# A change to a kernel

A Trainium2 kernel in raw Bass. Each change is traced through the code before it is run; then its result is given, and at the end why.

## The reference

~~~python
import numpy as np
import jax
import jax.numpy as jnp
def _softmax(x, axis=-1):
    return jax.nn.softmax(x, axis=axis)
def _gelu(x):
    return jax.nn.gelu(x, approximate=True)
def _silu(x):
    return jax.nn.silu(x)
def _sigmoid(x):
    return jax.nn.sigmoid(x)
def _layernorm(x, axis=-1, eps=1e-05):
    m = jnp.mean(x, axis=axis, keepdims=True)
    v = jnp.var(x, axis=axis, keepdims=True)
    return (x - m) / jnp.sqrt(v + eps)
def _scatter_add(tgt, idx, src, axis=0):
    return tgt.at[idx].add(src)
def _segment_sum(src, seg, n):
    return jax.ops.segment_sum(src, seg, n)
kernel_name = 'mk_prb_d1_jaxref_r4_09bffb'
def setup_inputs(seed: int=0):
    np.random.seed(seed)
    _w = jnp.asarray
    def _L0_attn_setup():
        import jax, jax.numpy as jnp
        import numpy as np
        import math
        N_EMBD = 512
        N_HEADS = 16
        HEAD_DIM = N_EMBD // N_HEADS
        CTX = 512
        def alibi_bias(seq_len: int, n_heads: int) -> jnp.ndarray:
            i = jnp.arange(seq_len)[:, None]
            j = jnp.arange(seq_len)[None, :]
            pos = jnp.where(j <= i, (j - i).astype(jnp.float32), 0.0)
            slopes = 2.0 ** (-8.0 / jnp.arange(1, n_heads + 1, dtype=jnp.float32))
            return slopes[:, None, None] * pos[None, :, :]
        def causal_mask(seq_len: int) -> jnp.ndarray:
            i = jnp.arange(seq_len)[:, None]
            j = jnp.arange(seq_len)[None, :]
            return jnp.where(j > i, -jnp.inf, 0.0).astype(jnp.float32)
        key = jax.random.key(seed)
        k_x, k_qkv, k_o = jax.random.split(key, 3)
        scale = 1.0 / math.sqrt(N_EMBD)
        x = jax.random.normal(k_x, (2, CTX, N_EMBD), dtype=jnp.float32)
        W_qkv = jax.random.normal(k_qkv, (N_EMBD, 3 * N_EMBD), dtype=jnp.float32) * scale
        W_o = jax.random.normal(k_o, (N_EMBD, N_EMBD), dtype=jnp.float32) * scale
        return {'x': x, 'W_qkv': W_qkv, 'W_o': W_o}
    _L0_attn_in = _L0_attn_setup()
    def _L0_ffn_setup():
        import jax, jax.numpy as jnp
        import numpy as np
        B, S, H, E = (4, 512, 512, 8)
        key = jax.random.key(seed)
        k_x, k_wg, k_w, k_b = jax.random.split(key, 4)
        x = jax.random.normal(k_x, (B, S, H), dtype=jnp.float32)
        wg = jax.random.normal(k_wg, (H, E), dtype=jnp.float32) * (1.0 / np.sqrt(H))
        W = jax.random.normal(k_w, (E, H, H), dtype=jnp.float32) * (1.0 / np.sqrt(H))
        b = jax.random.normal(k_b, (E, H), dtype=jnp.float32) * 0.01
        return {'x': x, 'wg': wg, 'W': W, 'b': b}
    _L0_ffn_in = _L0_ffn_setup()
    _d = {'L0_attn_x': _L0_attn_in['x'], 'L0_attn_W_qkv': _L0_attn_in['W_qkv'], 'L0_attn_W_o': _L0_attn_in['W_o'], 'L0_ffn_wg': _L0_ffn_in['wg'], 'L0_ffn_W': _L0_ffn_in['W'], 'L0_ffn_b': _L0_ffn_in['b']}
    _x0 = _d['L0_attn_x']
    _d['L0_attn_x'] = jax.random.normal(jax.random.fold_in(jax.random.key(seed), 1), (2, 2048, 512), dtype=_x0.dtype)
    del _x0
    return _d
def reference(L0_attn_x, L0_attn_W_qkv, L0_attn_W_o, L0_ffn_wg, L0_ffn_W, L0_ffn_b):
    def _L0_attn_ref(x, W_qkv, W_o):
        import jax, jax.numpy as jnp
        import numpy as np
        import math
        N_EMBD = 512
        N_HEADS = 16
        HEAD_DIM = N_EMBD // N_HEADS
        CTX = 512
        def alibi_bias(seq_len: int, n_heads: int) -> jnp.ndarray:
            i = jnp.arange(seq_len)[:, None]
            j = jnp.arange(seq_len)[None, :]
            pos = jnp.where(j <= i, (j - i).astype(jnp.float32), 0.0)
            slopes = 2.0 ** (-8.0 / jnp.arange(1, n_heads + 1, dtype=jnp.float32))
            return slopes[:, None, None] * pos[None, :, :]
        def causal_mask(seq_len: int) -> jnp.ndarray:
            i = jnp.arange(seq_len)[:, None]
            j = jnp.arange(seq_len)[None, :]
            return jnp.where(j > i, -jnp.inf, 0.0).astype(jnp.float32)
        bsz, seq_len, n_embd = x.shape
        qkv = jnp.einsum('bsd,de->bse', x, W_qkv)
        q, k, v = jnp.split(qkv, 3, axis=-1)
        def to_heads(t):
            return t.reshape(bsz, seq_len, N_HEADS, HEAD_DIM).transpose(0, 2, 1, 3)
        q, k, v = (to_heads(q), to_heads(k), to_heads(v))
        attn = jnp.einsum('bhqd,bhkd->bhqk', q, k) / math.sqrt(HEAD_DIM)
        attn = attn + alibi_bias(seq_len, N_HEADS)[None] + causal_mask(seq_len)[None, None]
        attn = jax.nn.softmax(attn, axis=-1)
        y = jnp.einsum('bhqk,bhkd->bhqd', attn, v)
        y = y.transpose(0, 2, 1, 3).reshape(bsz, seq_len, n_embd)
        return jnp.einsum('bsd,de->bse', y, W_o)
    def _L0_ffn_ref(x, wg, W, b):
        import jax, jax.numpy as jnp
        import numpy as np
        B, S, H, E = (4, 512, 512, 8)
        Bv, Sv, Hv = x.shape
        Ev = W.shape[0]
        xt = x.reshape(-1, Hv)
        logits = xt @ wg
        probs = jax.nn.softmax(logits, axis=-1)
        idx = jnp.argmax(probs, axis=-1)
        gate = jnp.take_along_axis(probs, idx[:, None], axis=1)
        onehot = jax.nn.one_hot(idx, Ev, dtype=x.dtype)
        expert_out = jnp.einsum('nh,eoh->neo', xt, W) + b[None, :, :]
        combine = onehot * gate
        out = jnp.einsum('ne,neo->no', combine, expert_out)
        return out.reshape(Bv, Sv, Hv)
    x = L0_attn_x
    xn = _layernorm(x, axis=-1)
    x = x + _L0_attn_ref(xn, L0_attn_W_qkv, L0_attn_W_o) + _L0_ffn_ref(xn, L0_ffn_wg, L0_ffn_W, L0_ffn_b)
    return x
_drawn_inputs = setup_inputs
def setup_inputs(seed=0):
    import zlib
    import numpy as np
    out = dict(_drawn_inputs(seed))
    spreads = {}
    factors = {'L0_ffn_b': 8.0}
    for name, (base, spread) in spreads.items():
        noise = np.random.default_rng([zlib.crc32(name.encode()), seed]).standard_normal(out[name].shape)
        drawn = base * np.exp(spread * noise) if base else spread * noise
        out[name] = jnp.asarray(drawn.astype(out[name].dtype))
    for name, factor in factors.items():
        out[name] = (out[name] * factor).astype(out[name].dtype)
    return out
~~~

## The kernel

This version passes the check below. Parts that the changes do not touch are left out, as marked.

~~~python
from contextlib import ExitStack
import numpy as np
import concourse.bass as bass
from concourse import mybir
from concourse.alu_op_type import AluOpType as ALU
F32 = mybir.dt.float32
F32R = mybir.dt.float32r
BF16 = mybir.dt.bfloat16
I32 = mybir.dt.int32
ACT = mybir.ActivationFunctionType
AX = mybir.AxisListType
P = 128
B, S, D = 2, 2048, 512
H, DH = 16, 32
E = 8
N = B * S
CH = 512
NCH = N // CH
TPC = CH // P
NT = N // P
KC = D // P
HG = P // DH
G = B * H // HG
GB = H // HG
QT = S // P
QC = S // CH
SLOT_TILES = NT + E - 1
Y_BUFS = 2
EPS = 1e-5
NEG = -1e30
LOWEST = -3e38
SCALE = float(np.float32(1.0) / np.sqrt(np.float32(DH)))
SLOPES = [float(np.float32(2.0) ** (np.float32(-8.0) / np.float32(i))) for i in range(1, H + 1)]
ROW_ALIBI = 3 * DH
# ... lines 35 to 40 stand in the diff
NMU = len(MAX_UNITS)
NSU = NR * HG
S_BANKS, M_BANKS, P_SLOTS = 3, 3, 4
PAIR_OF = {}
for _r, (_c, _jb) in enumerate(ROUNDS):
    if _jb < TPC * _c:
# ... lines 47 to 52 stand in the diff
def spread(events, rounds):
    n = len(rounds)
    return {r: events[len(events) * k // n:len(events) * (k + 1) // n] for k, r in enumerate(rounds)}
def units_of(dg, *chunks):
    return [(dg, UNIT, u) for c in chunks for u in OF_CHUNK[c]]
def plan(parts, chains):
    out = [[] for _ in range(NR)]
# ... lines 60 to 67 left out
RATE = NMU // NR
STREAM = units_of(1, *range(QC))
EARLY = STREAM[:RATE * (NR - AHEAD)]
LATE = [(0, UNIT, u) for _, _, u in STREAM[RATE * (NR - AHEAD):]]
PLAN_MID = plan([spread(LATE, range(0, AHEAD)), spread(EARLY, range(AHEAD, NR))],
# ... lines 73 to 75 left out
PLAN_FIRST = plan([spread(units_of(0, 2), range(0, 9)), spread(units_of(0, 3), range(9, 21)),
                   spread(units_of(1, 0, 1, 2), range(21, NR - 2)), spread(EARLY[OF_CHUNK[3][0]:], range(NR - 2, NR))],
                  [(0, 1, 0), (0, 2, 9), (0, 3, 21), (1, 0, 24), (1, 1, 30), (1, 2, NR - 2)])
def max_banks(this, before, ahead):
# ... lines 80 to 82 left out
    for k, e in enumerate(mine):
        bank = (len(mine) - 1 - k) % M_BANKS
        last = None
# ... lines 86 to 96 left out
def plan_of(g, last):
    if last:
        return PLAN_LAST, BANKS_LAST
    if isinstance(g, int) and g == 0:
        return PLAN_FIRST, BANKS_FIRST
    return PLAN_MID, BANKS_MID
LEAVE_AT = {(LAST_ROUND[c] + 2) % NR: ((LAST_ROUND[c] + 2) // NR, c) for c in range(QC)}
# ... lines 104 to 111 stand in the diff
    if not isinstance(count, int) or count > 0:
        eng.wait_ge(sem, count)
def earlier_user(u, ring, per_group):
# ... lines 115 to 117 left out
def prenorm_alibi_attention_plus_top1_experts(nc, x, w_qkv, w_o, w_g, w_e, b_e, out):
# ... lines 119 to 121 left out
    m.q_hi_d = nc.dram_tensor("q_hi_d", [G, P, S], F32).ap()
    m.q_lo_d = nc.dram_tensor("q_lo_d", [G, P, S], F32).ap()
    m.k_hi_d = nc.dram_tensor("k_hi_d", [G, P, S], F32).ap()
    m.k_lo_d = nc.dram_tensor("k_lo_d", [G, P, S], F32).ap()
    m.v_d = nc.dram_tensor("v_d", [N, D], F32).ap()
    m.xn_d = nc.dram_tensor("xn_d", [N, D], F32).ap()
    m.y_d = nc.dram_tensor("y_d", [G, P, S], F32).ap()
    m.slot_token_d = nc.dram_tensor("slot_token_d", [SLOT_TILES * P, 1], I32).ap()
# ... lines 130 to 142 stand in the diff
        m.tile_expert = sb("tile_expert", [1, SLOT_TILES + 1], I32)
        project_and_route(nc, m)
        with ExitStack() as c:
            with nc.sbuf_tensor("w_nat", [P, 2, E, KC, D], F32) as m.w_nat:
                pass
            m.q_aug = c.enter_context(nc.sbuf_tensor("q_aug", [P, 2, HG, S], F32R))
            m.k_aug = c.enter_context(nc.sbuf_tensor("k_aug", [P, 2, HG, S], F32R))
# ... lines 150 to 156 left out
def project_and_route(nc, m):
# ... lines 158 to 164 left out
    with ExitStack() as c:
        sb = lambda n, s, d: c.enter_context(nc.sbuf_tensor(n, s, d))
        pb = lambda n, s, d: c.enter_context(nc.psum_tensor(n, s, d))
        sem = lambda n: c.enter_context(nc.semaphore(n))
# ... lines 169 to 201 left out
        sk = sb("sk", [P, KEYS], F32)
        sk_hi = sb("sk_hi", [P, KEYS], F32R)
        sk_lo = sb("sk_lo", [P, KEYS], F32R)
# ... lines 205 to 210 stand in the diff
        probs = sb("probs", [P, NT, E], F32)
        cand = sb("cand", [P, NT, E], F32)
        hot = sb("hot", [P, NT, E], F32)
        hot_bf = sb("hot_bf", [P, NT, E], BF16)
        totals = sb("totals", [P, NT, E], F32)
        run = [sb("run0", [P, NT, E], F32), sb("run1", [P, NT, E], F32)]
        place = sb("place", [P, NT, E], F32)
        col = sb("col", [P, NT], F32)
        rcp = sb("rcp", [P, NT], F32)
        slot = sb("slot_of_token", [P, NT], I32)
        slot_row = sb("slot_row", [P, NT], I32)
        slot_tile = sb("slot_tile", [P, NT], I32)
        rank_i = sb("rank_i", [P, E], I32)
        rank_f = sb("rank_f", [P, E], F32)
        full_i = sb("full_i", [P, NT], I32)
        full_f = sb("full_f", [P, NT], F32)
        tile_i = sb("tile_i", [P, SLOT_TILES], I32)
        tile_f = sb("tile_f", [P, SLOT_TILES], F32)
        more_than = sb("more_than", [P, E, NT], F32)
# ... lines 230 to 239 left out
        log_ps = pb("log_ps", [P, NT, 2 * E], F32)
        rank_ps, total_ps = (trans_ps[:, b, 0:NT * E].rearrange("p (n e) -> p n e", e=E) for b in (0, 1))
# ... lines 242 to 249 left out
        lo_stored = [sem(f"lo_stored{i}") for i in range(BANKS)]
        v_stored = [sem("v_stored0"), sem("v_stored1")]
        w_loaded, wg_loaded = [sem(f"w_loaded{k}") for k in range(KC)], sem("wg_loaded")
# ... lines 253 to 258 stand in the diff
            sem("counted"))
        def chunk_pairs(eng, body):
            body(0, 0, True)
# ... lines 262 to 267 left out
        with nc.Block() as block:
            @block.sync
            def _(sp):
# ... lines 271 to 280 left out
                def body(i, half, more):
                    ch = 2 * i + half
                    batch, cc = i // (QC // 2), (i % (QC // 2)) * 2 + half
                    sp.wait_ge(xn_done, (ch + 1) * TPC)
                    sp.dma_start(xn_c[ch], xn[:, half]).then_inc(xn_stored[half], 16)
                    if not isinstance(i, int) or i < NCH // 2 - 1:
# ... lines 287 to 300 left out
                for s in v_stored:
                    sp.wait_ge(s, 16 * NCH * TPC // 2)
                for s in xn_stored:
# ... lines 304 to 319 stand in the diff
                    nc.gpsimd.memset(cols_row[0:1, 0, here], SLOPES[h]).then_inc(cols_set, 1)
                    nc.gpsimd.memset(cols_row[0:1, 1, here], float(h * S)).then_inc(cols_set, 1)
                pool.wait_ge(cols_set, 2 * H)
                pool.dma_start(slope_col[:, 0:1], cols_row[0:1, 0, :]).then_inc(cols_loaded, 16)
# ... lines 324 to 329 stand in the diff
                nc.gpsimd.iota(full_i[:], [[P, NT]], base=0, channel_multiplier=0).then_inc(made, 1)
                nc.gpsimd.iota(tile_i[:], [[1, SLOT_TILES]], base=0, channel_multiplier=0).then_inc(made, 1)
                pool.wait_ge(made, 5)
                nc.gpsimd.affine_select(out=tri[:], in_=tri[:], compare_op=ALU.is_gt, fill=0.0, base=0,
                                        pattern=[[1, P]], channel_multiplier=-1).then_inc(made, 1)
                nc.gpsimd.iota(key_i[:], [[1, KEYS]], base=0, channel_multiplier=KEYS).then_inc(tables, 1)
# ... lines 336 to 338 left out
                pool.wait_ge(cols_loaded, 32)
                nc.gpsimd.tensor_scalar(key_f[:], key_all[:], passed_col[:, 0:1], None, ALU.subtract).then_inc(tables, 1)
                pool.wait_ge(tables, 3)
# ... lines 342 to 347 stand in the diff
                for r in range(2 * QC):
                    for c in range(QC):
                        fill = one_f if c == r // 2 else zero_f
                        pool.dma_start(m.q_rows_d[r, :, c * CH:(c + 1) * CH], fill[0:HG, 0:CH]).then_inc(rows_stored, 16)
                for c in range(QC):
# ... lines 353 to 362 left out
                    pool.wait_ge(tables, t + 4)
                    pool.dma_start(k_row[2 * c], sk_hi[:].bitcast(F32)).then_inc(alibi_stored, 16)
                    pool.dma_start(k_row[2 * c + 1], sk_lo[:].bitcast(F32)).then_inc(alibi_stored, 16)
# ... lines 366 to 372 stand in the diff
                def norm(ch, i, half):
                    for a in range(TPC):
                        if isinstance(ch, int) and ch == 0 and a < TPC - 1:
                            dve.wait_ge(x_first[a], 16)
                        elif a == TPC - 1 or not (isinstance(ch, int) and ch == 0):
# ... lines 378 to 381 left out
                    nc.vector.tensor_tensor(mean2[:], stats[:, :, 1], stats[:, :, 4], ALU.add).then_inc(var_done, 1)
                    nc.vector.tensor_tensor(diff[:], stats[:, :, 1], stats[:, :, 4], ALU.subtract).then_inc(var_done, 1)
                    nc.vector.tensor_tensor(spread[:], stats[:, :, 2], stats[:, :, 5], ALU.add).then_inc(var_done, 1)
# ... lines 385 to 388 left out
                    nc.vector.tensor_scalar(between[:], diff_sq[:], 0.25, EPS, ALU.mult, ALU.add).then_inc(var_done, 1)
                    dve.wait_ge(var_done, v + 6)
                    nc.vector.scalar_tensor_tensor(var_eps[:], spread[:], 1.0 / D, between[:], ALU.mult,
                                                   ALU.add).then_inc(var_done, 1)
# ... lines 393 to 399 left out
                    nc.vector.tensor_scalar(factor[:], near_one[:], -0.5, 1.5, ALU.mult, ALU.add).then_inc(var_done, 1)
# ... lines 401 to 413 left out
                steps = [0]
                def step(ins):
                    steps[0] += 1
                    ins.then_inc(step_done, 1)
                    dve.wait_ge(step_done, steps[0])
# ... lines 419 to 430 left out
                def gates():
                    dve.wait_ge(exp_done, 1)
# ... lines 433 to 514 left out
            def _(act):
# ... lines 516 to 522 left out
                def body(i, half, more):
# ... lines 524 to 529 left out
                    for e in range(NQK):
                        if e == AHEAD and more:
                            high_parts(ch + 1, 1 - half)
                        if not more and e == 3:
                            act.wait_ge(shifted, 1)
                            nc.scalar.activation(ex[:], lg[:], ACT.Exp).then_inc(exp_done, 1)
# ... lines 536 to 599 left out
def attend(nc, m):
    with ExitStack() as c:
        sb = lambda n, s, d: c.enter_context(nc.sbuf_tensor(n, s, d))
        pb = lambda n, s, d: c.enter_context(nc.psum_tensor(n, s, d))
        sem = lambda n: c.enter_context(nc.semaphore(n))
        q_aug, k_aug = m.q_aug, m.k_aug
        v_sb = sb("v_sb", [P, 2, QT, P], F32)
        probs = sb("probs_sb", [P, P_SLOTS, HG, CH], F32)
        pair_sum = sb("pair_sum", [P, 2, HG, CH], F32)
        part_max = sb("part_max", [P, QT * HG, QC], F32)
        neg_max = sb("neg_max", [P, P], F32)
        max_hi = sb("max_hi", [HG * TPC, 2, P], F32R)
        max_lo = sb("max_lo", [HG * TPC, 2, P], F32R)
        acc_sb = sb("acc_sb", [P, 2, 2, CH], F32)
        y_sb, den_sb = acc_sb[:, :, 0], acc_sb[:, :, 1]
        den_fold = sb("den_fold", [P, CH // DH], F32)
        score_ps = pb("score_ps", [P, S_BANKS, CH], F32)
# ... lines 617 to 619 left out
        aug_loaded = [sem("aug_loaded0"), sem("aug_loaded1")]
        first_loaded = [sem(f"first_loaded{cc}") for cc in range(QC - 1)]
# ... lines 622 to 627 left out
        scored, exp_done, pv_done, pair_added, pair_used = (
            sem("scored"), sem("probs_ready"), sem("pv_done"), sem("pair_added"), sem("pair_used"))
        experts_loaded = sem("experts_loaded")
# ... lines 631 to 638 stand in the diff
            for g in range(1, G - 1):
                step(g, g % 2, False, False)
            step(G - 1, 1, False, True)
        def base(eng, g, per_group):
            if isinstance(g, int):
                return g * per_group
            r = eng.alloc_register(f"base{nc.next_id()}")
            eng.reg_mov(r, g * per_group)
            return eng.snap(r, min_val=2 * per_group, max_val=G * per_group)
        with nc.Block() as block:
            @block.sync
            def _(sp):
                def load_qk(g, half, here, loaded):
                    gb = g % GB
                    for part, (kk, qq) in enumerate(((m.k_hi_d, m.q_hi_d), (m.k_lo_d, m.q_hi_d), (m.k_hi_d, m.q_lo_d))):
                        rows = slice(part * DH, (part + 1) * DH)
                        for aug, d in ((k_aug, kk), (q_aug, qq)):
                            sp.dma_start(aug[rows, half, :, here].bitcast(F32),
                                         d[g].rearrange("(h d) n -> d h n", d=DH)[:, :, here]).then_inc(loaded, 16)
# ... lines 658 to 663 stand in the diff
                        for cc in range(QC - 1):
                            load_qk(g, half, slice(cc * CH, (cc + 1) * CH), first_loaded[cc])
                    else:
                        load_qk(g, half, slice(0, S), aug_loaded[half])
# ... lines 668 to 670 left out
                    if isinstance(g, int) and g == 0:
                        load_qk(g, half, slice(S - CH, S), aug_loaded[half])
                def max_rows(g, cc, half):
                    n, here = g * QC + cc, slice(cc * CH, (cc + 1) * CH)
                    sp.wait_ge(max_lo_done, n + 1)
                    for row, part in ((ROW_MAX, max_hi), (ROW_MAX + 1, max_lo)):
                        for hh in range(HG):
                            sp.dma_start(q_aug[row:row + 1, half, hh, here].bitcast(F32),
                                         part[hh * TPC:(hh + 1) * TPC, cc % 2].bitcast(F32)).then_inc(max_rows_loaded[cc % 2], 16)
                def y_out(g, cc):
                    sp.wait_ge(y_done, g * QC + cc + 1)
                    sp.dma_start(m.y_d[g, :, cc * CH:(cc + 1) * CH], y_sb[:, cc % 2]).then_inc(y_stored[cc % 2], 16)
                def step(g, half, first, last):
                    if first:
# ... lines 685 to 687 left out
                    else:
                        sp.wait_ge(pv_done, g * NR)
# ... lines 690 to 719 left out
                for s in y_stored:
                    sp.wait_ge(s, 16 * G * QC // 2)
                sp.wait_ge(experts_loaded, 16 * E)
            @block.gpsimd
            def _(pool):
                nc.gpsimd.iota(token[:], [[P, NT]], base=0, channel_multiplier=1).then_inc(token_made, 1)
                pool.wait_ge(token_made, 1)
                def place_tokens(k):
                    for t in range(k * SCATTERS, (k + 1) * SCATTERS):
                        pool.indirect_dma_start(m.slot_token_d, bass.IndirectOffsetOnAxis(ap=m.slot_cell[:, t:t + 1], axis=0),
                                                token[:, t:t + 1], None).then_inc(tokens_stored, 16)
                def normalise(g, cc):
                    n = g * QC + cc
# ... lines 733 to 757 stand in the diff
            @block.vector
            def _(dve):
                nc.vector.memset(neg_max[:], 0.0).then_inc(max_blank, 1)
                dve.wait_ge(max_blank, 1)
                part = part_max[:].rearrange("p (h i) k -> p h i k", h=HG)
                def take_max(u, bank, units):
                    i, kc, hh = MAX_UNITS[u]
                    w = min(CH, (i + 1) * P - kc * CH)
                    dve.wait_ge(max_scored, units + (u + 1))
                    if kc == i // TPC:
                        nc.vector.tensor_tensor_reduce(max_ps[:, bank, 0:w], max_ps[:, bank, 0:w], m.mask_row[:, CH - w:CH],
                                                       1.0, LOWEST, ALU.add, ALU.max,
                                                       part_max[:, hh * QT + i, kc:kc + 1]).then_inc(max_taken, 1)
                    else:
                        nc.vector.tensor_reduce(part_max[:, hh * QT + i, kc:kc + 1], max_ps[:, bank, 0:w], AX.X,
                                                ALU.max).then_inc(max_taken, 1)
                def fold(g, cc, units):
                    n = g * QC + cc
                    dve.wait_ge(max_taken, units + (OF_CHUNK[cc][-1] + 1))
                    wait_past(dve, max_turned, n)
                    nc.vector.tensor_reduce(neg_max[:, 0:HG * TPC].rearrange("p (h i) -> p h i", h=HG),
                                            part[:, :, cc * TPC:(cc + 1) * TPC, 0:cc + 1], AX.X, ALU.max,
                                            negate=True).then_inc(neg_done, 1)
                def low_rows(g, cc, bank):
                    dve.wait_ge(max_hi_done, g * QC + cc + 1)
# ... lines 783 to 792 left out
                def invert(g, cc, k):
                    n = g * QC + cc
                    if k == 0:
                        dve.wait_ge(pv_done, g * NR + LAST_ROUND[cc] + 1)
                        wait_past(dve, y_done, n - 1)
                        nc.vector.transpose(den_sb[:, cc % 2], den_ps).then_inc(inverted, 1)
                    elif k == 1:
                        dve.wait_ge(inverted, n * INVERT_STEPS + 1)
                        nc.vector.reciprocal(den_fold[:], den_sb[:, cc % 2].rearrange("p (s d) -> p s d", d=DH)[:, :, 0]).then_inc(
                            inverted, 1)
                    else:
                        dve.wait_ge(inverted, n * INVERT_STEPS + 2)
                        nc.vector.transpose(den_sb[:, cc % 2].rearrange("p (s d) -> p s d", d=DH),
                                            den_fold[:].unsqueeze(2).to_broadcast([P, CH // DH, DH])).then_inc(inverted, 1)
                def step(g, half, first, last):
                    events, banks = plan_of(g, last)
                    units = base(dve, g, NMU), None if last else base(dve, g + 1, NMU)
                    for r in range(NR):
                        maxima(events[r], banks, g, units)
                        if r in INVERT_AT:
                            back, cc, k = INVERT_AT[r]
# ... lines 814 to 820 left out
            def _(act):
                def maxima(events, banks, g):
                    for dg, kind, n in events:
                        if kind == SPLIT:
                            act.wait_ge(max_turned, (g + dg) * QC + n + 1)
                            wait_past(act, max_rows_loaded[n % 2], MAX_ROWS * ((g + dg) * (QC // 2) + n // 2))
                            nc.scalar.activation(max_hi[:, n % 2], max_ps[0:HG * TPC, banks[dg, TURN, n][0], 0:P],
                                                 ACT.Copy).then_inc(max_hi_done, 1)
                def leave(g, cc):
                    act.wait_ge(pv_done, g * NR + LAST_ROUND[cc] + 1)
                    wait_past(act, y_stored[cc % 2], 16 * (g * (QC // 2) + cc // 2))
                    nc.scalar.activation(y_sb[:, cc % 2], y_ps, ACT.Copy).then_inc(accs_left, 1)
                def step(g, half, first, last):
                    events, banks = plan_of(g, last)
                    units, rounds, adds = base(act, g, NSU), base(act, g, NR), base(act, g, NPAIR * HG)
                    for r, (cc, jb) in enumerate(ROUNDS):
                        maxima(events[r], banks, g)
                        off = max(0, jb - TPC * cc) * P
                        back, e = earlier_user(r, P_SLOTS, NR)
                        if not (first and back):
                            act.wait_ge(pv_done, rounds + (e + 1 - back * NR))
                            if e in PAIR_OF:
                                act.wait_ge(pair_added, adds + ((PAIR_OF[e] + 1 - back * NPAIR) * HG))
                        for hh in range(HG):
                            act.wait_ge(scored, units + (r * HG + hh + 1))
                            nc.scalar.activation(probs[:, r % P_SLOTS, hh, off:CH],
                                                 score_ps[:, (r * HG + hh) % S_BANKS, off:CH],
                                                 ACT.Exp).then_inc(exp_done, 1)
                        if r in LEAVE_AT:
                            back, done = LEAVE_AT[r]
                            if not (first and back):
                                leave(g - back, done)
                maxima(PLAN_BEFORE[0], BANKS_BEFORE, 0)
                groups(act, step)
                leave(G - 1, QC - 1)
            @block.tensor
            def _(pe):
                def bank_free(event, g, taken):
                    if event:
# ... lines 860 to 862 left out
                        else:
                            pe.wait_ge(max_lo_done, (g + dg) * QC + n + 1)
                def max_unit(half, u, bank):
                    i, kc, hh = MAX_UNITS[u]
                    w = min(CH, (i + 1) * P - kc * CH)
                    nc.tensor.matmul(max_ps[:, bank, 0:w], q_aug[0:ROW_MAX, half, hh, i * P:(i + 1) * P],
                                     k_aug[0:ROW_MAX, half, hh, kc * CH:kc * CH + w], start=True, stop=True).then_inc(max_scored, 1)
# ... lines 870 to 880 stand in the diff
                            max_unit((half + dg) % 2, n, bank)
                        else:
                            pe.wait_ge(neg_done, (g + dg) * QC + n + 1)
                            nc.tensor.transpose(max_ps[:, bank, 0:P], neg_max[:], m.ident[:]).then_inc(max_turned, 1)
# ... lines 885 to 901 stand in the diff
                        last = nc.tensor.matmul(den_ps[hh * DH:(hh + 1) * DH, :], m.ones[:], pair_sum[:, p % 2, hh],
                                                start=start, stop=False)
                    last.then_inc(pair_used, 1)
                def probs_of(g, r, exps):
                    cc, jb = ROUNDS[r]
# ... lines 907 to 913 stand in the diff
                    cc, jb = ROUNDS[r]
                    off = max(0, jb - TPC * cc) * P
                    probs_of(g, r, exps)
                    if r - 2 in PAIR_LAST.values():
                        pair_product(PAIR_OF[r - 2], ROUNDS[r - 2] == (cc, 1), adds)
                    if r not in PAIR_OF:
                        for hh in range(HG):
                            nc.tensor.matmul(den_ps[hh * DH:(hh + 1) * DH, off:CH], m.ones[:],
                                             probs[:, r % P_SLOTS, hh, off:CH], start=jb == 0, stop=r == LAST_ROUND[cc])
                def value_products(g, half, r, exps):
                    cc, jb = ROUNDS[r]
                    off = max(0, jb - TPC * cc) * P
                    if not has_row_sums(r):
                        probs_of(g, r, exps)
                    for hh in range(HG):
                        last = nc.tensor.matmul(y_ps[hh * DH:(hh + 1) * DH, off:CH],
                                                v_sb[:, half, jb, hh * DH:(hh + 1) * DH],
                                                probs[:, r % P_SLOTS, hh, off:CH], start=jb == 0, stop=r == LAST_ROUND[cc])
# ... lines 932 to 938 stand in the diff
                    plan, banks = plan_of(g, last)
                    for r0 in range(0, NR + 2, 2):
                        for r in (r0, r0 + 1) if r0 < NR else ():
                            events = [e for e in plan[r] if e[1] in (UNIT, TURN)]
                            if ROUNDS[r][1] == 0:
                                cc = ROUNDS[r][0]
                                pe.wait_ge(max_rows_loaded[cc % 2], MAX_ROWS * (g * (QC // 2) + cc // 2 + 1))
                            for hh in range(HG):
                                score_unit(half, r, hh, first, exps)
                                maxima(events[len(events) * hh // HG:len(events) * (hh + 1) // HG], banks, g, half, taken)
                        for r in (r0 - 2, r0 - 1) if r0 else ():
# ... lines 950 to 956 stand in the diff
def run_experts(nc, m):
    with ExitStack() as c:
        sb = lambda n, s, d: c.enter_context(nc.sbuf_tensor(n, s, d))
        pb = lambda n, s, d: c.enter_context(nc.psum_tensor(n, s, d))
        sem = lambda n: c.enter_context(nc.semaphore(n))
        wT_hi, wT_lo = (t[:].rearrange("p a h n -> p (a h n)").rearrange("p (e k d) -> p e k d", e=E, k=KC)
                        for t in (m.q_aug, m.k_aug))
# ... lines 964 to 966 left out
        rows = sb("rows", [P, 2, D], F32)
# ... lines 968 to 992 left out
        with nc.Block() as block:
# ... lines 994 to 1043 left out
            def _(dve):
# ... lines 1045 to 1055 left out
                def body(j, i, half, more):
# ... lines 1057 to 1061 left out
                    nc.vector.tensor_tensor(y_rows[:, half], prod_ps[:, half], bias_all[:, e], ALU.add).then_inc(y_done, 1)
# ... lines 1063 to 1102 left out
def combine(nc, m):
    BUFS = 4
    with ExitStack() as c:
        sb = lambda n, s, d: c.enter_context(nc.sbuf_tensor(n, s, d))
        pb = lambda n, s, d: c.enter_context(nc.psum_tensor(n, s, d))
        sem = lambda n: c.enter_context(nc.semaphore(n))
# ... lines 1109 to 1121 left out
        with nc.Block() as block:
# ... lines 1123 to 1161 left out
            def _(dve):
# ... lines 1163 to 1168 left out
                for ch in range(NCH):
                    dve.wait_ge(x_loaded[ch % BUFS], 16 * (ch // BUFS + 1))
                    for a in range(TPC):
# ... lines 1172 to 1176 left out
                        nc.vector.tensor_tensor(r_sb[:, a], attn_ps[:, n % (2 * TPC)], x_sb[:, ch % BUFS, a], ALU.add).then_inc(added, 1)
                        dve.wait_ge(added, n + 1)
                        nc.vector.scalar_tensor_tensor(o_sb[:, ch % 2, a], e_sb[:, ch % BUFS, a],
                                                       m.gate[:, bass.ds(n, 1)], r_sb[:, a],
                                                       ALU.mult, ALU.add).then_inc(out_done, 1)
# ... lines 1182 to 1209 left out
~~~

## The check

Each version is built for the chip and then run in the instruction-level simulator with its race detector on. The run must end, and the outputs must be finite and agree with the reference within bounds. A version can fail by a data race, a semaphore race, a deadlock, NaN or inf, wrong values, a read of memory that it has not written, or a refusal by the build. The simulator fills memory that was never written with NaN and refuses most reads of bytes that still belong to an earlier tile.

## Change 1, to the kernel above

~~~diff
--- before.py
+++ after.py
@@ -35,6 +35,10 @@
 ROW_MAX = ROW_ALIBI + 2 * QC
 ROWS = ROW_MAX + 2
 AUG_ROWS = ROWS - ROW_ALIBI
+SUB = DH
+STEPS = CH // SUB
+DIAG_ROWS = ROWS + STEPS
+MASKED = -2.0 ** 100
 ROUNDS = [(c, jb) for c in range(QC) for jb in range(TPC * (c + 1))]
 NR = len(ROUNDS)
 MAX_UNITS = [(i, kc, hh) for i in range(QT) for kc in range(i // TPC + 1) for hh in range(HG)]
@@ -47,6 +51,8 @@
         PAIR_OF[_r] = len(PAIR_OF) // 2
 NPAIR = len(PAIR_OF) // 2
 PAIR_LAST = {p: r for r, p in PAIR_OF.items()}
+DIAG_OF = {r: n for n, r in enumerate(r for r in range(NR) if r not in PAIR_OF)}
+NDIAG = len(DIAG_OF)
 LAST_ROUND = [max(r for r, (cc, _) in enumerate(ROUNDS) if cc == c) for c in range(QC)]
 UNIT, FOLD, TURN, SPLIT = "unit", "fold", "turn", "split"
 OF_CHUNK = [[u for u, (i, _, _) in enumerate(MAX_UNITS) if i // TPC == c] for c in range(QC)]
@@ -104,8 +110,9 @@
 INVERT_STEPS = 3
 INVERT_AT = {(LAST_ROUND[c] + 2 + k) % NR: ((LAST_ROUND[c] + 2 + k) // NR, c, k)
              for c in range(QC) for k in range(INVERT_STEPS)}
-Y_BEFORE_PAIR = {min([p for p in range(NPAIR) if PAIR_LAST[p] > (LAST_ROUND[c] + 2 + INVERT_STEPS) % NR] or [NPAIR]):
-                 ((LAST_ROUND[c] + 2 + INVERT_STEPS) // NR, c) for c in range(QC)}
+SUMMED_OR_CLEARED = sorted([*PAIR_LAST.values(), *DIAG_OF])
+Y_BEFORE_ROUND = {min(r for r in SUMMED_OR_CLEARED if r > (LAST_ROUND[c] + 2 + INVERT_STEPS) % NR):
+                  ((LAST_ROUND[c] + 2 + INVERT_STEPS) // NR, c) for c in range(QC)}
 class Memory:
     pass
 def wait_past(eng, sem, count):
@@ -130,13 +137,13 @@
     m.slot_y_d = nc.dram_tensor("slot_y_d", [SLOT_TILES * P, D], F32).ap()
     m.k_rows_d = nc.dram_tensor("k_rows_d", [AUG_ROWS, H, S], F32).ap()
     m.q_rows_d = nc.dram_tensor("q_rows_d", [AUG_ROWS, HG, S], F32).ap()
+    m.steps_d = nc.dram_tensor("steps_d", [2, STEPS, CH], F32).ap()
     with ExitStack() as held:
         def sb(name, shape, dt):
             return held.enter_context(nc.sbuf_tensor(name, shape, dt))
         m.ident = sb("ident", [P, P], F32)
         m.ident_bf = sb("ident_bf", [P, P], BF16)
         m.mask_row = sb("mask_row", [P, CH], BF16)
-        m.mask_kq = sb("mask_kq", [P, P], BF16)
         m.ones = sb("ones", [P, DH], F32)
         m.slot_cell = sb("slot_cell", [P, NT], I32)
         m.gate = sb("gate", [P, NT], F32)
@@ -205,6 +212,7 @@
         one_f = sb("one_f", [P, CH], F32)
         zero_f = sb("zero_f", [P, CH], F32)
         key_rel = sb("key_rel", [P, KEYS], F32)
+        steps = sb("steps", [STEPS, 2, CH], F32)
         lg = sb("lg", [P, NT, E], F32)
         lg2 = sb("lg2", [P, NT, E], F32)
         ex = sb("ex", [P, NT, E], F32)
@@ -253,6 +261,7 @@
         w_hi_done, w_lo_done, wg_done = sem("w_hi_done"), sem("w_lo_done"), sem("wg_done")
         blank, ident_done, cols_set, cols_loaded, filled, tables = (
             sem("blank"), sem("ident_done"), sem("cols_set"), sem("cols_loaded"), sem("filled"), sem("tables"))
+        step_made = sem("step_made")
         rows_stored, zeros_stored, alibi_stored = sem("rows_stored"), sem("zeros_stored"), sem("alibi_stored")
         made, logits_ready, shifted, exp_done, step_done, hot_ready, counted = (
             sem("made"), sem("logits_ready"), sem("shifted"), sem("exp_done"), sem("step_done"), sem("hot_ready"),
@@ -304,16 +313,14 @@
                     sp.wait_ge(s, 16 * NCH // 2)
             @block.gpsimd
             def _(pool):
-                for t in (m.ident, m.ident_bf, m.mask_row, m.mask_kq):
+                for t in (m.ident, m.ident_bf, m.mask_row):
                     nc.gpsimd.memset(t[:], 0.0).then_inc(blank, 1)
-                pool.wait_ge(blank, 4)
+                pool.wait_ge(blank, 3)
                 for t in (m.ident, m.ident_bf):
                     nc.gpsimd.affine_select(out=t[:], in_=t[:], compare_op=ALU.not_equal, fill=1.0, base=0,
                                             pattern=[[-1, P]], channel_multiplier=1).then_inc(ident_done, 1)
                 nc.gpsimd.affine_select(out=m.mask_row[:, CH - P:CH], in_=m.mask_row[:, CH - P:CH], compare_op=ALU.is_ge, fill=NEG, base=0,
                                         pattern=[[-1, P]], channel_multiplier=1)
-                nc.gpsimd.affine_select(out=m.mask_kq[:], in_=m.mask_kq[:], compare_op=ALU.is_ge, fill=NEG, base=0,
-                                        pattern=[[1, P]], channel_multiplier=-1)
                 nc.gpsimd.memset(m.ones[:], 1.0)
                 for h in range(H):
                     here = slice(h * EIGHTS, (h + 1) * EIGHTS)
@@ -324,6 +331,16 @@
                 pool.dma_start(passed_col[:, 0:1], cols_row[0:1, 1, :]).then_inc(cols_loaded, 16)
                 nc.gpsimd.memset(one_f[:], 1.0).then_inc(filled, 1)
                 nc.gpsimd.memset(zero_f[:], 0.0).then_inc(filled, 1)
+                nc.gpsimd.memset(steps[:, 0], 1.0).then_inc(step_made, 1)
+                nc.gpsimd.memset(steps[:, 1], 0.0).then_inc(step_made, 1)
+                pool.wait_ge(step_made, 2)
+                nc.gpsimd.affine_select(out=steps[:, 0], in_=steps[:, 0], compare_op=ALU.is_ge, fill=0.0, base=0,
+                                        pattern=[[1, CH]], channel_multiplier=-SUB).then_inc(step_made, 1)
+                nc.gpsimd.affine_select(out=steps[:, 1], in_=steps[:, 1], compare_op=ALU.is_ge, fill=MASKED, base=SUB - 1,
+                                        pattern=[[-1, CH]], channel_multiplier=SUB).then_inc(step_made, 1)
+                pool.wait_ge(step_made, 4)
+                nc.gpsimd.affine_select(out=steps[:, 0], in_=steps[:, 0], compare_op=ALU.is_ge, fill=0.0, base=SUB - 1,
+                                        pattern=[[-1, CH]], channel_multiplier=SUB).then_inc(step_made, 1)
                 nc.gpsimd.memset(tri[:], 1.0).then_inc(made, 1)
                 nc.gpsimd.memset(ones_bf[:], 1.0).then_inc(made, 1)
                 nc.gpsimd.iota(rank_i[:], [[-1, E]], base=E, channel_multiplier=0).then_inc(made, 1)
@@ -342,6 +359,8 @@
                 pool.wait_ge(group_done, 1)
                 pool.wait_ge(filled, 2)
                 q_row, k_row = (t.rearrange("r h (s n) -> r (h s) n", n=KEYS) for t in (m.q_rows_d, m.k_rows_d))
+                pool.wait_ge(step_made, 5)
+                pool.dma_start(m.steps_d.rearrange("t r n -> r t n"), steps[:]).then_inc(rows_stored, 16)
                 for r in (2 * QC, 2 * QC + 1):
                     pool.dma_start(k_row[r], one_f[:, 0:KEYS]).then_inc(rows_stored, 16)
                     pool.dma_start(q_row[r], zero_f[0:HG * EIGHTS, 0:KEYS]).then_inc(rows_stored, 16)
@@ -366,7 +385,7 @@
                 pool.dma_start(m.slot_token_d.rearrange("(p n) o -> p (n o)", p=P),
                                zero_f[:, 0:SLOT_TILES].bitcast(I32)).then_inc(zeros_stored, 16)
                 pool.wait_ge(zeros_stored, 16)
-                pool.wait_ge(rows_stored, 16 * (4 + 2 * QC * QC))
+                pool.wait_ge(rows_stored, 16 * (5 + 2 * QC * QC))
                 pool.wait_ge(alibi_stored, 32 * QC)
             @block.vector
             def _(dve):
@@ -631,8 +650,10 @@
         accs_left, inverted, y_done = sem("accs_left"), sem("inverted"), sem("y_done")
         token = sb("token", [P, NT], I32)
         SCATTERS = 4
+        cleared = sem("cleared")
         token_made, tokens_stored = sem("token_made"), sem("tokens_stored")
         AUG = 16 * 8
+        FIRST_AUG = AUG + 16 * 2
         MAX_ROWS = 16 * 2 * HG
         def groups(eng, step):
             step(0, 0, True, False)
@@ -658,6 +679,12 @@
                     sp.dma_start(k_aug[ROW_ALIBI:ROWS, half, :, here].bitcast(F32),
                                  m.k_rows_d.rearrange("r (g h) n -> g r h n", h=HG)[gb][:, :, here]).then_inc(loaded, 16)
                     sp.dma_start(q_aug[ROW_ALIBI:ROWS, half, :, here].bitcast(F32), m.q_rows_d[:, :, here]).then_inc(loaded, 16)
+                    if isinstance(g, int) and g < 2:
+                        times = HG * (here.stop - here.start) // CH
+                        for aug, t in ((q_aug, 0), (k_aug, 1)):
+                            sp.dma_start(aug[ROWS:DIAG_ROWS, half, :, here].bitcast(F32).rearrange("r h (c n) -> r (h c) n", n=CH)
+                                         if times > HG else aug[ROWS:DIAG_ROWS, half, :, here].bitcast(F32),
+                                         m.steps_d[t].unsqueeze(1).to_broadcast([STEPS, times, CH])).then_inc(loaded, 16)
                 def load(g, half):
                     wait_past(sp, pv_done, (g - 1) * NR)
                     if isinstance(g, int) and g == 0:
@@ -733,25 +760,35 @@
                     pool.wait_ge(accs_left, n + 1)
                     pool.wait_ge(inverted, (n + 1) * INVERT_STEPS)
                     nc.gpsimd.tensor_tensor(y_sb[:, cc % 2], y_sb[:, cc % 2], den_sb[:, cc % 2], ALU.mult).then_inc(y_done, 1)
+                def add_pair(p, r1, first, exps, used):
+                    s0, s1 = (r1 - 1) % P_SLOTS, r1 % P_SLOTS
+                    if not (first and p < 2):
+                        pool.wait_ge(pair_used, used + (p - 1))
+                    for hh in range(HG):
+                        pool.wait_ge(exp_done, exps + (r1 * HG + hh + 1))
+                        nc.gpsimd.tensor_tensor(pair_sum[:, p % 2, hh], probs[:, s0, hh], probs[:, s1, hh],
+                                                ALU.add).then_inc(pair_added, 1)
+                def clear(r, exps):
+                    cc, jb = ROUNDS[r]
+                    off = (jb - TPC * cc) * P
+                    square = probs[:, r % P_SLOTS, :, off:off + P]
+                    pool.wait_ge(exp_done, exps + (r + 1) * HG)
+                    nc.gpsimd.affine_select(out=square, in_=square, compare_op=ALU.is_ge, fill=0.0, base=0,
+                                            pattern=[[0, HG], [1, P]], channel_multiplier=-1).then_inc(cleared, 1)
                 def step(g, half, first, last):
                     exps, used = base(pool, g, NSU), base(pool, g, NPAIR)
-                    for p in range(NPAIR + 1):
-                        if p in Y_BEFORE_PAIR:
-                            back, cc = Y_BEFORE_PAIR[p]
+                    for r in SUMMED_OR_CLEARED:
+                        if r in Y_BEFORE_ROUND:
+                            back, cc = Y_BEFORE_ROUND[r]
                             if not (first and back):
                                 normalise(g - back, cc)
-                        if p == NPAIR:
-                            break
-                        if first and 1 <= p <= NT // SCATTERS:
-                            place_tokens(p - 1)
-                        r1 = PAIR_LAST[p]
-                        s0, s1 = (r1 - 1) % P_SLOTS, r1 % P_SLOTS
-                        if not (first and p < 2):
-                            pool.wait_ge(pair_used, used + (p - 1))
-                        for hh in range(HG):
-                            pool.wait_ge(exp_done, exps + (r1 * HG + hh + 1))
-                            nc.gpsimd.tensor_tensor(pair_sum[:, p % 2, hh], probs[:, s0, hh], probs[:, s1, hh],
-                                                    ALU.add).then_inc(pair_added, 1)
+                        if r in DIAG_OF:
+                            clear(r, exps)
+                        else:
+                            p = PAIR_OF[r]
+                            if first and 1 <= p <= NT // SCATTERS:
+                                place_tokens(p - 1)
+                            add_pair(p, r, first, exps, used)
                 groups(pool, step)
                 normalise(G - 1, QC - 1)
                 pool.wait_ge(tokens_stored, 16 * NT)
@@ -870,11 +907,11 @@
                 def maxima(events, banks, g, half, taken):
                     for dg, kind, n in events:
                         if (dg, kind, n) == (1, UNIT, 0):
-                            pe.wait_ge(aug_loaded[1 - half], AUG * ((g + 1) // 2 + 1))
+                            pe.wait_ge(aug_loaded[1 - half], FIRST_AUG + AUG * ((g + 1) // 2))
                         if isinstance(g, int) and g == 0 and (dg, kind, n) == (0, UNIT, OF_CHUNK[1][0]):
-                            pe.wait_ge(first_loaded[1], AUG)
+                            pe.wait_ge(first_loaded[1], FIRST_AUG)
                         if isinstance(g, int) and g == 0 and (dg, kind, n) == (0, UNIT, OF_CHUNK[QC - 1][0]):
-                            pe.wait_ge(aug_loaded[0], AUG)
+                            pe.wait_ge(aug_loaded[0], FIRST_AUG)
                         bank, earlier = banks[dg, kind, n]
                         bank_free(earlier, g, taken)
                         if kind == UNIT:
@@ -885,17 +922,13 @@
                 def score_unit(half, r, hh, first, exps):
                     cc, jb = ROUNDS[r]
                     off = max(0, jb - TPC * cc) * P
-                    diag = jb >= TPC * cc
                     u = r * HG + hh
                     back, e = earlier_user(u, S_BANKS, NSU)
                     if not (first and back):
                         pe.wait_ge(exp_done, exps + (e + 1 - back * NSU))
-                    last = nc.tensor.matmul(score_ps[:, u % S_BANKS, off:CH], k_aug[0:ROWS, half, hh, jb * P:(jb + 1) * P],
-                                            q_aug[0:ROWS, half, hh, cc * CH + off:(cc + 1) * CH], start=True, stop=not diag)
-                    if diag:
-                        last = nc.tensor.matmul(score_ps[:, u % S_BANKS, off:off + P], m.ident_bf[:], m.mask_kq[:],
-                                                start=False, stop=True)
-                    last.then_inc(scored, 1)
+                    rows = slice(0, DIAG_ROWS if r in DIAG_OF else ROWS)
+                    nc.tensor.matmul(score_ps[:, u % S_BANKS, off:CH], k_aug[rows, half, hh, jb * P:(jb + 1) * P],
+                                     q_aug[rows, half, hh, cc * CH + off:(cc + 1) * CH], start=True, stop=True).then_inc(scored, 1)
                 def pair_product(p, start, adds):
                     for hh in range(HG):
                         pe.wait_ge(pair_added, adds + (p * HG + hh + 1))
@@ -907,7 +940,10 @@
                     if jb == 0:
                         wait_past(pe, accs_left, g * QC + cc)
                         wait_past(pe, inverted, (g * QC + cc) * INVERT_STEPS - INVERT_STEPS + 1)
-                    pe.wait_ge(exp_done, exps + (r + 1) * HG)
+                    if r in DIAG_OF:
+                        pe.wait_ge(cleared, g * NDIAG + DIAG_OF[r] + 1)
+                    else:
+                        pe.wait_ge(exp_done, exps + (r + 1) * HG)
                 def has_row_sums(r):
                     return r not in PAIR_OF or r - 2 in PAIR_LAST.values()
                 def row_sums(g, r, exps, adds):
@@ -932,7 +968,7 @@
                     last.then_inc(pv_done, 1)
                 def step(g, half, first, last):
                     if first:
-                        pe.wait_ge(first_loaded[2], AUG)
+                        pe.wait_ge(first_loaded[2], FIRST_AUG)
                     pe.wait_ge(v_loaded[half], 16 * (g // 2 + 1))
                     exps, adds = base(pe, g, NSU), base(pe, g, NPAIR * HG)
                     taken = base(pe, g, NMU), None if last else base(pe, g + 1, NMU)
@@ -950,7 +986,7 @@
                             if has_row_sums(r):
                                 row_sums(g, r, exps, adds)
                             value_products(g, half, r, exps)
-                pe.wait_ge(first_loaded[0], AUG)
+                pe.wait_ge(first_loaded[0], FIRST_AUG)
                 events = [e for e in PLAN_BEFORE[0] if e[1] in (UNIT, TURN)]
                 maxima(events, BANKS_BEFORE, 0, 0, (0, None))
                 groups(pe, step)
~~~

### Trace

1. Hunks in order.
- Constants: `SUB` = 32, `STEPS` = 16, `ROWS` = 96+8+2 = 106, `DIAG_ROWS` = 122, `MASKED` = -2^100.
- `DIAG_OF`: the unpaired rounds, `NDIAG` = 16.
- `Y_BEFORE_ROUND` replaces `Y_BEFORE_PAIR`.
- DRAM `steps_d` [2,16,512]; `mask_kq` removed; SBUF `steps` [16,2,512]; semaphore `step_made`.
- Pool set-up: `blank` 4 to 3, five writes of `steps`, one more DMA on `rows_stored`.
- `cleared`, `FIRST_AUG` = 160.
- `load_qk`: two more DMAs into partitions 106..121 of `q_aug` and `k_aug` for g < 2.
- Pool loop by round, new `clear` on `probs`.
- PE: changed load waits, one score matmul over `DIAG_ROWS`, `probs_of` waits on `cleared`.

2. Rounds. NR = 40. Chunk 0: rounds 0-3, all diagonal. Chunk 1: 4-7 paired, 8-11 diagonal. Chunk 2: 12-19 paired, 20-23 diagonal. Chunk 3: 24-35 paired, 36-39 diagonal. NPAIR = 12. `SUMMED_OR_CLEARED` = 0-3, 5, 7, 8-11, 13, 15, 17, 19, 20-23, odd 25-35, 36-39. `LAST_ROUND` = 3, 11, 23, 39; plus 5 mod 40 gives 8, 16, 28, 4. Keys: 9 (0,0), 17 (0,1), 29 (0,2), 5 (1,3). Four distinct keys, each chunk normalised once, in order.

3. Building `steps`. The convention follows from the removed `mask_kq` line: keep the input where base + multiplier·partition + pattern ≥ 0. `steps[:,0]` row r is 1 for 32r ≤ n ≤ 32r+31. `steps[:,1]` row r is 0 for n ≤ 32r+31, else MASKED. Waits at 2, 4 and 5 separate memset, select, second select and DMA; each wait covers every increment issued so far. `rows_stored`: 1 + 4 + 32 = 37 DMAs = `5 + 2*QC*QC`. `blank`: three memsets, wait 3. The removed select carried no increment, so no wait leaves with it.

4. Arithmetic of the extra rows. The product adds MASKED where key mod 512 > 32·(query block) + 31. In a diagonal round key and query share a chunk, so only strictly later 32-key blocks are masked. For jb−4cc = 1, keys 128..255, queries from 128: query 300 has block 9, limit 319, nothing masked. 0·MASKED = 0, and −2^100 is finite; exp gives 0. Non-diagonal rounds read `0:ROWS` only, and `max_unit` reads `0:ROW_MAX`. The mask is correct at block grain.

5. Can the unmasked future keys overflow exp? Inside a 32×32 block the score minus the causal maximum is exponentiated before `clear`. The largest slope is 2^(−0.5) = 0.707, times 31 gives at most 21.9 of ALiBi excess. Scaled q·k has about unit variance, so the spread adds about 10. exp(32) is far under the fp32 limit at exp(88). `clear` keeps n − p ≥ 0 in the [128,4,128] square and fills 0, which is the causal triangle for every head. Values stay finite.

6. The new loads. Group 0 loads 512-wide slices: `times` = 4, destination [16,4,512], source broadcast [16,4,512]. Group 1 loads `slice(0,S)`: `times` = 16; within one half the h step is S = 4·512, so `(h c)` merges into [16,16,512] inside each partition. The Trainium skill, DMA: Bandwidth & Descriptors, allows a repeated source and forbids a repeated destination; each destination element is named once, and the last dim is contiguous. Groups 2-7 do not reload rows 106..121; `max_rows` writes rows 104 and 105 only, so they persist. Both halves are covered.

7. Load semaphores. Each `first_loaded[cc]` gets 10 DMAs = 160. `aug_loaded[0]`: g=0 gives 160, g=2 288, g=4 416. `aug_loaded[1]`: g=1 160, g=3 288, g=7 544. Wait in group g is on `1-half`: g=0 160 on [1]; g=1 160+128 = 288 on [0]; g=2 288 on [1]; g=6 160+384 = 544 on [1]. Each equals a full load, and the next load on that half waits on `pv_done`. Counts agree.

8. `cleared`. Pool increments 16 per group in round order. PE waits g·16 + index + 1: first 1, group 3 round 20 gives 48+8+1 = 57, last 112+16 = 128. `clear` waits `exp_done` at (r+1)·4, so it follows ACT's writes. ACT rewrites slot r%4 at round r+4 after `pv_done` of round r, which follows the `cleared` wait. `row_sums` calls `probs_of` first, and every diagonal round has row sums. The RAW and WAR chains on the square close.

9. Pool neighbours. Does `clear` write a slot that an earlier `add_pair` still reads? Round 7 reads slots 2, 3; clear(8) writes slot 0, last read by add_pair(5). ACT's round 8 waited `pair_added` for round 4's pair, and clear(8) waits on that exp. clear(10) writes slot 2 behind the same chain for pair 1. After clear(3), add_pair(5) reads slots 0, 1, rewritten by ACT after `pv_done`. Ordered by semaphores throughout.

10. Does the reordered Pool queue close a cycle? normalise(g,0) sits before clear(9). It needs `accs_left` from ACT after round 5 and three `inverted` steps from DVE at rounds 5, 6, 7. `leave` needs `pv_done` of round 3, hence clear(3), earlier in the queue, and `y_stored` from normalise(g−1,2), also earlier. DVE up to round 7 needs PE's maxima events through round 7, issued in block r0 = 6, before PE's value product of round 9 (block r0 = 10). Inverting waits `y_done` n−1, two chunks back. No cycle.
normalise(g−1,3) sits before add_pair at round 5, after clear(0..3). It needs `leave` after ACT round 1 (`pv_done` of round 39, clear(39) earlier) and DVE rounds 1-3. PE's value product of round 0 waits `accs_left` g·4, given by that same `leave`, and `inverted` at (n−1)·3+1, DVE round 1. None needs Pool beyond round 3. clear(2), clear(3) need exps of rounds 2, 3, scored in block r0 = 2 before the product of round 0.
Keys 17 and 29 match the old positions before pairs 4 and 8. add_pair(13), p=2, waits `pair_used` 1, from `row_sums(7)`, which needs only pairs 0. add_pair(5), p=0, waits the previous group's p=10 product at round 35.

11. PSUM. Each score bank now gets one matmul with start and stop; `scored` still rises once per unit, 160 per group. K = 122 from partition 0 is within 128. `clear` runs on SBUF, legal for GpSimd.

12. Space and left-out lines. `steps` adds 4 KiB per partition in the first phase and `mask_kq` frees 256 B; the total cannot be formed, lines 169-201 being left out. Lines 964-1102, which reuse `q_aug`, and any other reader of `mask_kq` or `blank` are left out.

13. Weighing. No printed line gives a certain fault. The riskiest new access is Pool's in-place write of `probs`, closed by `pool.wait_ge(exp_done, exps + (r + 1) * HG)` and `pe.wait_ge(cleared, ...)`. Residual risk is a build refusal of the broadcast DMA, the three-dim select or space, then a cycle through unseen plan lines. The forecast is a pass.

Verdict before the run: it passes the check (chance of passing: 77 in 100).

### Result

The version passed the check.

## Why change 1 passed

A near version produced NaN or inf:

~~~text
NonfiniteError: dt.float32@score_ps_set+1024:[[1536, 128], [1, 512]]_acted has 1 nonfinite elements, 0.00152587890625%
~~~

From that version to this one (the hunks that bear on the fault; 8 others are left out):

~~~diff
--- before.py
+++ after.py
@@ -36,4 +36,8 @@
 ROWS = ROW_MAX + 2
 AUG_ROWS = ROWS - ROW_ALIBI
+SUB = DH
+STEPS = CH // SUB
+DIAG_ROWS = ROWS + STEPS
+MASKED = -2.0 ** 100
 ROUNDS = [(c, jb) for c in range(QC) for jb in range(TPC * (c + 1))]
 NR = len(ROUNDS)
@@ -325,4 +332,14 @@
                 nc.gpsimd.memset(one_f[:], 1.0).then_inc(filled, 1)
                 nc.gpsimd.memset(zero_f[:], 0.0).then_inc(filled, 1)
+                nc.gpsimd.memset(steps[:, 0], 1.0).then_inc(step_made, 1)
+                nc.gpsimd.memset(steps[:, 1], 0.0).then_inc(step_made, 1)
+                pool.wait_ge(step_made, 2)
+                nc.gpsimd.affine_select(out=steps[:, 0], in_=steps[:, 0], compare_op=ALU.is_ge, fill=0.0, base=0,
+                                        pattern=[[1, CH]], channel_multiplier=-SUB).then_inc(step_made, 1)
+                nc.gpsimd.affine_select(out=steps[:, 1], in_=steps[:, 1], compare_op=ALU.is_ge, fill=MASKED, base=SUB - 1,
+                                        pattern=[[-1, CH]], channel_multiplier=SUB).then_inc(step_made, 1)
+                pool.wait_ge(step_made, 4)
+                nc.gpsimd.affine_select(out=steps[:, 0], in_=steps[:, 0], compare_op=ALU.is_ge, fill=0.0, base=SUB - 1,
+                                        pattern=[[-1, CH]], channel_multiplier=SUB).then_inc(step_made, 1)
                 nc.gpsimd.memset(tri[:], 1.0).then_inc(made, 1)
                 nc.gpsimd.memset(ones_bf[:], 1.0).then_inc(made, 1)
@@ -343,4 +360,6 @@
                 pool.wait_ge(filled, 2)
                 q_row, k_row = (t.rearrange("r h (s n) -> r (h s) n", n=KEYS) for t in (m.q_rows_d, m.k_rows_d))
+                pool.wait_ge(step_made, 5)
+                pool.dma_start(m.steps_d.rearrange("t r n -> r t n"), steps[:]).then_inc(rows_stored, 16)
                 for r in (2 * QC, 2 * QC + 1):
                     pool.dma_start(k_row[r], one_f[:, 0:KEYS]).then_inc(rows_stored, 16)
@@ -660,4 +680,10 @@
                                  m.k_rows_d.rearrange("r (g h) n -> g r h n", h=HG)[gb][:, :, here]).then_inc(loaded, 16)
                     sp.dma_start(q_aug[ROW_ALIBI:ROWS, half, :, here].bitcast(F32), m.q_rows_d[:, :, here]).then_inc(loaded, 16)
+                    if isinstance(g, int) and g < 2:
+                        times = HG * (here.stop - here.start) // CH
+                        for aug, t in ((q_aug, 0), (k_aug, 1)):
+                            sp.dma_start(aug[ROWS:DIAG_ROWS, half, :, here].bitcast(F32).rearrange("r h (c n) -> r (h c) n", n=CH)
+                                         if times > HG else aug[ROWS:DIAG_ROWS, half, :, here].bitcast(F32),
+                                         m.steps_d[t].unsqueeze(1).to_broadcast([STEPS, times, CH])).then_inc(loaded, 16)
                 def load(g, half):
                     wait_past(sp, pv_done, (g - 1) * NR)
@@ -901,6 +927,7 @@
                     if not (first and back):
                         pe.wait_ge(exp_done, exps + (e + 1 - back * NSU))
-                    nc.tensor.matmul(score_ps[:, u % S_BANKS, off:CH], k_aug[0:ROWS, half, hh, jb * P:(jb + 1) * P],
-                                     q_aug[0:ROWS, half, hh, cc * CH + off:(cc + 1) * CH], start=True, stop=True).then_inc(scored, 1)
+                    rows = slice(0, DIAG_ROWS if r in DIAG_OF else ROWS)
+                    nc.tensor.matmul(score_ps[:, u % S_BANKS, off:CH], k_aug[rows, half, hh, jb * P:(jb + 1) * P],
+                                     q_aug[rows, half, hh, cc * CH + off:(cc + 1) * CH], start=True, stop=True).then_inc(scored, 1)
                 def pair_product(p, start, adds):
                     for hh in range(HG):
~~~

The weakest place is the exponential of a diagonal round. `clear` zeroes future keys only after `nc.scalar.activation(probs[...], score_ps[...], ACT.Exp)`, and the maximum subtracted is the causal one. In the original kernel the `mask_kq` matmul added `NEG` before that same `Exp`.

The near version scored with `0:ROWS` only, so keys up to 127 positions ahead reached `Exp` unmasked. The largest slope is 2^(−0.5) = 0.707, and 127 × 0.707 = 89.8 exceeds 88.7, where fp32 exp overflows. The message fits. Offset 1024 in a row of 1536 is score bank 2, and 0.0015% is 1 of 128 × 512, so `off` was 0. The element is likely a steep head near the tile's far corner; the message does not name it.

The protecting line is `rows = slice(0, DIAG_ROWS if r in DIAG_OF else ROWS)`. The 16 extra rows from `steps` add `MASKED` = −2^100 to every key past the query's 32-block. At most 31 future keys remain, an excess of 21.9.

The rule comes from the message: the simulator refuses a nonfinite activation result when it is produced, even if `clear` would overwrite it later. The bound comes from `SLOPES` and the `steps` rows; the lines that build the ALiBi rows are partly left out. Behaviour on a chip: not run.

The trace in hindsight. Step 5 decided the case, with step 4: 31 × 0.707 = 21.9 against the overflow point near 88.7. Step 13 ranked Pool's in-place write as the riskiest access; the near version's failure points to the `Exp` before `clear` instead.

Step 5's "spread adds about 10" was an estimate, and its linear ALiBi growth over future keys rested on left-out lines. Steps 8 and 9 rested on the unseen body of `earlier_user`, step 10 on unseen plan lines, step 12 on unseen allocations.

The result settles, for the build and the simulator only, the broadcast DMA, the three-dim select, space and the absence of a cycle.

To carry over. When a causal mask moves from before the exponential to after it, bound the unmasked excess: largest ALiBi slope times farthest unmasked future key, plus the score spread, against 88.7 for fp32. The simulator stops at a nonfinite activation result even when a later select would overwrite it.
